# A change to a kernel

A Trainium2 kernel in Tile. Each change is traced through the code before it is run; then its result is given, and at the end why.

## The inputs

The reference program's inputs, by name, type and shape:

~~~text
x: float32 [4, 128, 64, 64]
L0_conv_pe: float32 [4096, 128]
L0_conv_norm_g: float32 [128]
L0_conv_norm_b: float32 [128]
L0_conv_conv1_w: float32 [128, 1, 3, 3]
L0_conv_conv1_b: float32 [128]
L0_conv_ca1_w: float32 [32, 128]
L0_conv_ca2_w: float32 [128, 32]
L0_conv_conv2_w: float32 [128, 1, 3, 3]
L0_conv_conv2_b: float32 [128]
L0_conv_head_w: float32 [1, 128]
L0_conv_head_b: float32 [1]
L0_conv_in_proj_w: float32 [512, 128]
L0_conv_conv1d_w: float32 [256, 4]
L0_conv_conv1d_b: float32 [256]
L0_conv_x_proj_w: float32 [40, 256]
L0_conv_dt_proj_w: float32 [256, 8]
L0_conv_dt_proj_b: float32 [256]
L0_conv_A_log: float32 [256, 16]
L0_conv_D: float32 [256]
L0_conv_out_proj_w: float32 [128, 256]
L1_attn_W_in: float32 [128, 512]
L1_attn_W_delta: float32 [256, 256]
L1_attn_W_B: float32 [256, 256]
L1_attn_W_C: float32 [256, 256]
L1_attn_W_out: float32 [256, 128]
L1_attn_A: float32 [256, 256]
L1_attn_D: float32 [256]
L1_ffn_sigma: float32 [16]
L1_ffn_phi: float32 [4096, 16]
L1_ffn_M_u: float32 [4, 3, 128, 128]
L1_ffn_M_phi_plus: float32 [4, 16, 128, 128]
L1_ffn_M_phi_minus: float32 [4, 16, 128, 128]
L1_ffn_log_weights: float32 [4]
L1_ffn_gumbel: float32 [4]
~~~

## The kernel

This version passes the check below. Parts that the changes do not touch are left out, as marked.

~~~python
from contextlib import ExitStack
import concourse.bass as bass
import concourse.tile as tile
from concourse import mybir
from concourse.masks import make_identity
from concourse._compat import with_exitstack
F32 = mybir.dt.float32
AF = mybir.ActivationFunctionType
ALU = mybir.AluOpType
PSUM = bass.MemoryType.PSUM
DRAM = bass.MemoryType.DRAM
AX = mybir.AxisListType.X
NB = 4
L = 4096
PT = 4
@with_exitstack
def layer0_front(ctx: ExitStack, tc, ident, half, w, x, xnt, permd, pqd, mud):
    nc = tc.nc
    cp = ctx.enter_context(tc.tile_pool(name="a_c", bufs=1))
    xp = ctx.enter_context(tc.tile_pool(name="a_x", bufs=1))
    sm = ctx.enter_context(tc.tile_pool(name="a_sm", bufs=2))
    pm = ctx.enter_context(tc.tile_pool(name="a_pm", bufs=6, space=PSUM))
    ps1 = ctx.enter_context(tc.tile_pool(name="a_p1", bufs=2, space=PSUM))
    def load(name, shape, src):
        t = cp.tile(shape, F32, name=name)
        nc.sync.dma_start(t, src)
        return t
    def column(name, src):
        return load(name, [src.shape[0], 1], src.unsqueeze(1))
# ... lines 30 to 37 left out
    d1 = cp.tile([128, PT, 128], F32, name="d1")
    d2 = cp.tile([128, PT, 128], F32, name="d2")
# ... lines 40 to 42 left out
    group = cp.tile([128, 32, 4], F32, name="group")
    nc.vector.memset(group, 0.25)
    nc.gpsimd.affine_select(
        out=group, in_=group, compare_op=ALU.is_ge, fill=0.0, base=0,
        pattern=[[-4, 32], [0, 4]], channel_multiplier=1,
    )
    nc.gpsimd.affine_select(
        out=group, in_=group, compare_op=ALU.is_ge, fill=0.0, base=3,
        pattern=[[4, 32], [0, 4]], channel_multiplier=-1,
    )
    ones = cp.tile([128, 128], F32, name="ones")
    nc.vector.memset(ones, 1.0)
    before = cp.tile([128, 2, 256], F32, name="before")
    nc.vector.memset(before, 1.0)
    nc.gpsimd.affine_select(
        out=before, in_=before, compare_op=ALU.is_gt, fill=0.0, base=0,
        pattern=[[128, 2], [-1, 256]], channel_multiplier=1,
    )
    index = cp.tile([128, 256], F32, name="index")
    nc.gpsimd.iota(
        index, pattern=[[1, 256]], base=0, channel_multiplier=0, allow_small_or_imprecise_dtypes=True
    )
    def bordered(name):
        t = xp.tile([128, 66, 66], F32, tag=name, name=name)
        nc.vector.memset(t[:, 0, :], 0.0)
        nc.vector.memset(t[:, 65, :], 0.0)
        nc.vector.memset(t[:, 1:65, 0:1], 0.0)
        nc.vector.memset(t[:, 1:65, 65:66], 0.0)
        return t, t[:, 1:65, 1:65]
    def conv(img, diag, taps, h, oy):
        ps = pm.tile([128, 8, 64], F32, tag="mm", name="conv")
        sum_ = sm.tile([128, 8, 64], F32, tag="conv", name="sum", bufs=3)
        for tap in range(9):
# ... lines 76 to 78 left out
            if tap < PT:
                nc.tensor.matmul(ps, diag[:, tap, :], rows, start=tap == 0, stop=tap == PT - 1)
            else:
                nc.vector.scalar_tensor_tensor(
                    sum_, rows, taps[:, tap : tap + 1], ps if tap == PT else sum_, ALU.mult, ALU.add
                )
        return sum_
    def by_patch(t, oy):
        return t.rearrange("c (py px oy ox) -> c oy py px ox", px=16, oy=4, ox=4)[:, oy]
# ... lines 88 to 90 left out
    def tokens(b):
        xs = xp.tile([128, 3 + L], F32, tag="xs", name="xs")[:, 0:L]
        nc.sync.dma_start(xs, x[b])
        yield
        st = sm.tile([128, 8, 6], F32, tag="st", name="st")
        for q in range(8):
            nc.vector.bn_stats(st[:, q, :], xs[:, bass.ts(q, 512)])
        mv = sm.tile([128, 2], F32, tag="mv", name="mv")
        nc.vector.bn_aggr(mv, st)
        yield
        gm = sm.tile([128, 1], F32, tag="gm", name="gm")
        sq = sm.tile([128, 1], F32, tag="sq", name="sq")
        same_group = group.rearrange("p a b -> p (a b)")
        gs = ps1.tile([128, 1], F32, tag="one", name="gs")
# ... lines 105 to 108 left out
        gs = ps1.tile([128, 1], F32, tag="one", name="gs")
        nc.tensor.matmul(gs, same_group, sq, start=True, stop=True)
        nc.vector.tensor_scalar(sq, gs, 1e-5, None, ALU.add)
        rs = sm.tile([128, 1], F32, tag="rs", name="rs")
        nc.gpsimd.tensor_tensor(rs, sq, half[:, 0:1], ALU.pow)
        yield
        xg, inside = bordered("xg")
# ... lines 116 to 118 left out
        xp1 = xp.tile([128, L], F32, tag="xp1", name="xp1")
# ... lines 120 to 124 left out
        x1 = xp.tile([128, 2, 16, 128], F32, tag="x1", name="x1", bufs=2)
        stx = sm.tile([128, 2, 16, 6], F32, tag="stx", name="stx")
        st1 = sm.tile([128, 2, 16, 6], F32, tag="st1", name="st1")
        mvx = sm.tile([128, 2, 16, 2], F32, tag="mvx", name="mvx")
        mv1 = sm.tile([128, 2, 16, 2], F32, tag="mv1", name="mv1")
        patches = xp1.rearrange("c (h p o) -> c h o p", h=2, o=16)
        for h in range(2):
            for oy in range(4):
                tp = pm.tile([128, 4, 128], F32, tag="mm", name="tp")
# ... lines 134 to 144 left out
        r1 = sm.tile([128, 2, 16], F32, tag="r1", name="r1")
        ve = sm.tile([128, 2, 16], F32, tag="ve", name="ve")
        nc.vector.tensor_scalar(ve, mv1[:, :, :, 1], 1e-5, None, ALU.add)
        nc.gpsimd.tensor_tensor(
            r1.rearrange("p h o -> p (h o)"), ve.rearrange("p h o -> p (h o)"), half[:, :32], ALU.pow
        )
        m1 = sm.tile([128, 2, 16], F32, tag="m1", name="m1")
        nc.vector.scalar_tensor_tensor(m1, mv1[:, :, :, 0], -1.0, r1, ALU.mult, ALU.mult)
        return xg, x1, mvx, r1, m1
    def ordered(b, xg, x1, mvx, r1, m1):
        f1, inside1 = bordered("f1")
        sums = sm.tile([128, 8], F32, tag="sums", name="sums")
# ... lines 157 to 170 left out
        mean = sm.tile([128, 1], F32, tag="mean", name="mean")
        nc.vector.tensor_reduce(mean, sums, AX, ALU.add)
        nc.vector.tensor_scalar(mean, mean, 1.0 / L, None, ALU.mult)
        hid = ps1.tile([32, 1], F32, tag="one", name="hid")
        nc.tensor.matmul(hid, ca1, mean, start=True, stop=True)
        hs = sm.tile([32, 1], F32, tag="hs", name="hs")
        nc.vector.tensor_scalar(hs, hid, 0.0, None, ALU.max)
        cap = ps1.tile([128, 1], F32, tag="one", name="cap")
        nc.tensor.matmul(cap, ca2, hs, start=True, stop=True)
        ca = sm.tile([128, 1], F32, tag="ca", name="ca")
        nc.scalar.activation(ca, cap, AF.Sigmoid)
        yield
        d2b = xp.tile([128, PT, 128], F32, tag="d2b", name="d2b")
        nc.vector.tensor_scalar(d2b, d2, ca, None, ALU.mult)
        w2b = sm.tile([128, 9], F32, tag="w2b", name="w2b")
        nc.vector.tensor_scalar(w2b, w2, ca, None, ALU.mult)
        yield
        f2 = xp.tile([128, L], F32, tag="f2", name="f2")
# ... lines 189 to 195 left out
        sc = ps1.tile([128, 2, 16], F32, tag="one", name="sc")
# ... lines 197 to 205 left out
        s1 = sm.tile([128, 2, 16], F32, tag="s1", name="s1")
        nc.scalar.activation(s1, sc, AF.Sigmoid, bias=head_b)
        s2 = sm.tile([128, 2, 16], F32, tag="s2", name="s2")
# ... lines 209 to 211 left out
        score = sm.tile([128, 2], F32, tag="score", name="score")
# ... lines 213 to 215 left out
        row = ps1.tile([128, 2, 128], F32, tag="one", name="row")
        for h in range(2):
            dg = sm.tile([128, 128], F32, tag="dg", name="dg")
            nc.vector.tensor_scalar(dg, ident, score[:, h : h + 1], None, ALU.mult)
            nc.tensor.matmul(row[:, h, :], ones, dg, start=True, stop=True)
        scores = sm.tile([128, 256], F32, tag="scores", name="scores")
        nc.vector.tensor_copy(scores, row.rearrange("p h j -> p (h j)"))
        perm = sm.tile([128, 2, 256], F32, tag="perm", name="perm")
        for h in range(2):
            more = sm.tile([128, 1], F32, tag="more", name="more")
            same = sm.tile([128, 1], F32, tag="same", name="same")
            junk = sm.tile([128, 256], F32, tag="junk", name="junk")
            mine = score[:, h : h + 1]
            nc.vector.tensor_scalar(junk, scores, mine, None, ALU.is_gt, ALU.add, accum_out=more)
            junk = sm.tile([128, 256], F32, tag="junk", name="junk")
# ... lines 231 to 236 left out
        for h in range(2):
            tp = ps1.tile([128, 2, 128], F32, tag="one", name="tp1")
            for k in range(2):
                nc.tensor.transpose(tp[:, k, :], perm[:, k, bass.ts(h, 128)], ident)
            pt = sm.tile([128, 256], F32, tag="pt", name="pt")
# ... lines 242 to 244 left out
        xn = xp.tile([128, 3 + L], F32, tag="xs", name="xn")
        nc.vector.memset(xn[:, 0:3], 0.0)
        ranked = xn[:, 3:].rearrange("c (r o) -> c o r", o=16)
        for o in range(0, 16, 2):
            ps = pm.tile([128, 2, 256], F32, tag="mm", name="ranked")
# ... lines 250 to 257 left out
    class Pieces:
        def __init__(self, pieces):
            self.pieces, self.result = pieces, None
        def go(self, n=1000):
            for _ in range(n):
                try:
                    next(self.pieces)
                except StopIteration as e:
                    self.result = self.result or e.value
                    return
    first = Pieces(tokens(0))
    first.go()
    for b in range(NB):
        rest = Pieces(ordered(b, *first.result))
        first = Pieces(tokens(b + 1)) if b + 1 < NB else Pieces(iter(()))
        first.go(1)
        for _ in range(4):
# ... lines 275 to 288 left out
NS = 16
SUB = 256
PJ = 512
@with_exitstack
def layer0_scan(ctx: ExitStack, tc, ident, w, x, xnt, permd, x2, omd, psum, following):
    nc = tc.nc
    ctx.enter_context(tc.manual_schedule())
    cp = ctx.enter_context(tc.tile_pool(name="b_c", bufs=1))
    big = ctx.enter_context(tc.tile_pool(name="b_big", bufs=2))
    sm = ctx.enter_context(tc.tile_pool(name="b_sm", bufs=1))
    wk = ctx.enter_context(tc.tile_pool(name="b_wk", bufs=3))
    dr = ctx.enter_context(tc.tile_pool(name="b_dr", bufs=2, space=DRAM))
    pa = ctx.enter_context(tc.tile_pool(name="b_pa", bufs=1, space=PSUM))
    ps_ = ctx.enter_context(tc.tile_pool(name="b_ps", bufs=1, space=PSUM))
    def load(name, shape, src):
        t = cp.tile(shape, F32, name=name)
        nc.sync.dma_start(t, src)
        return t
    def halves(name, src):
        return load(name, [128, 2], src.rearrange("(k p) -> p k", p=128))
# ... lines 309 to 318 left out
    diag = cp.tile([128, 2, 128], F32, name="diag")
    for k in range(2):
        nc.vector.tensor_scalar(diag[:, k, :], ident, dd[:, k : k + 1], None, ALU.mult)
    an = load("an", [128, 2, NS], w["A_log"].rearrange("(k p) n -> p k n", p=128))
    nc.scalar.activation(an, an, AF.Exp)
    nc.vector.tensor_scalar(an, an, -1.0, None, ALU.mult)
    ow = load("ow", [128, 2, 128], w["out_proj_w"].rearrange("(k p) c -> p k c", p=128))
    last = cp.tile([128, NS, 2], F32, name="last")
    factors = [pa.tile([128, 2, 2, SUB], F32, name=f"f{i}") for i in range(2)]
    for da in factors:
        nc.vector.memset(da[:, :, :, 0:1], 0.0)
    states = pa.tile([128, 2, 2, SUB], F32, name="states")
    def middle():
        return ps_.tile([128, 512], F32, tag="mm", name="mm")
    psum.append(middle)
    def project(b, unit, into):
        xz, dt, dx, af, bcd = into
        xin = big.tile([128, 3 + PJ], F32, tag="xin", name="xin")
        nc.sync.dma_start(xin, xnt[b][:, bass.ds(PJ * unit, 3 + PJ)])
        yield "free"
        yield "free"
        for k in range(2):
            yield "mm"
            ps = middle()
            for i in range(4):
                nc.tensor.matmul(
                    ps, taps[:, i, bass.ts(k, 128)], xin[:, bass.ds(i, PJ)], start=i == 0, stop=i == 3
                )
            yield "hold"
            yield "post"
            nc.scalar.activation(xz[:, k, :], ps, AF.Identity, bias=cb[:, k : k + 1])
        for k in range(2):
            yield "mm"
            ps = middle()
            nc.tensor.matmul(ps, win[:, bass.ts(2 + k, 128)], xin[:, 3:], start=True, stop=True)
            yield "post"
            nc.scalar.copy(xz[:, 2 + k, :], ps)
        yield "free"
        nc.scalar.activation(xz, xz, AF.Silu)
        yield "mm"
        ps = middle()
        for k in range(2):
            nc.tensor.matmul(ps[:96], xw[:, k, :], xz[:, k, :], start=k == 0, stop=k == 1)
        yield "post"
        bc = big.tile([96, PJ], F32, tag="bc", name="bc")
        nc.scalar.copy(bc, ps[:96])
        nc.sync.dma_start(bcd[0], bc[32 : 32 + NS, :])
        nc.sync.dma_start(bcd[1], bc[64 : 64 + NS, :])
        for k in range(2):
            yield "mm"
            ps = middle()
            nc.tensor.matmul(ps, dw[:, bass.ts(k, 128)], bc[0:8, :], start=True, stop=True)
            yield "post"
            nc.scalar.activation(dt[:, k, :], ps, AF.Identity, bias=db[:, k : k + 1])
        yield "free"
        nc.scalar.activation(dt, dt, AF.Softplus)
        yield "free"
        nc.gpsimd.tensor_tensor(dx, dt, xz[:, 0:2, :], ALU.mult)
        yield "free"
        yield "free"
        for i in range(PJ // SUB):
            for k in range(2):
                nc.scalar.activation(
                    af[:, i, :, k], an[:, k, :], AF.Exp, scale=dt[:, k, SUB * i : SUB * i + 1]
                )
    def output(b, unit, yg):
        yield "mm"
        ps = middle()
        for i in range(PJ // 128):
            for k in range(2):
                nc.tensor.matmul(
                    ps[:, bass.ts(i, 128)], yg[:, k, bass.ts(i, 128)], ow[:, k, :], start=k == 0, stop=k == 1
                )
        yield "post"
        ot = sm.tile([128, PJ // 128, 128], F32, tag="ot", name="ot", bufs=2)
        nc.scalar.copy(ot, ps.rearrange("p (i c) -> p i c", c=128))
        rows = omd[b].rearrange("h r o c -> (h r o) c")[bass.ts(unit, PJ)]
        nc.sync.dma_start(rows.rearrange("(i p) c -> p i c", p=128), ot)
    def put_back(b):
        def image(t, h, oy):
            return t[b].rearrange("c (y oy x) -> c y oy x", oy=4, x=64)[:, bass.ts(h, 8), oy, :]
        def load(i):
            h, oy = divmod(i, 4)
            xs = sm.tile([128, 8, 64], F32, tag="xs", name="xs", bufs=2)
            nc.sync.dma_start(xs, image(x, h, oy))
            om = sm.tile([128, 2, 4, 128], F32, tag="om", name="om", bufs=2)
            for r in range(2):
                nc.sync.dma_start(om[:, r], omd[b, r][:, bass.ts(oy, 4)])
            return xs, om
        for _ in range(3):
            yield "free"
        ahead = load(0)
        for i in range(8):
            h, oy = divmod(i, 4)
            (xs, om), ahead = ahead, load(i + 1) if i < 7 else None
            yield "free"
            yield "mm"
            ps = middle()
            for ox in range(4):
                for r in range(2):
                    nc.tensor.matmul(
                        ps[:, bass.ts(ox, 128)], om[:, r, ox, :], perm_t[:, b, r, bass.ts(h, 128)],
                        start=r == 0, stop=r == 1,
                    )
            yield "post"
            dst = xs.rearrange("c py (px ox) -> c py px ox", ox=4)
            nc.vector.tensor_tensor(
                dst, dst, ps.rearrange("c (ox py px) -> c py px ox", ox=4, px=16), ALU.add
            )
            nc.sync.dma_start(image(x2, h, oy), xs)
    units = [(b, unit) for b in range(NB) for unit in range(L // PJ)]
    pairs = NS // 2
    per = PJ // SUB * pairs
    steps = per * len(units)
    def place(j):
        return j // per, j % per // pairs, j % pairs
    def tiles():
        return (
            big.tile([128, 4, PJ], F32, tag="xz", name="xz", bufs=3),
            big.tile([128, 2, PJ], F32, tag="dt", name="dt", bufs=3),
            big.tile([128, 2, PJ], F32, tag="dx", name="dx", bufs=3),
            big.tile([128, PJ // SUB, NS, 2], F32, tag="af", name="af"),
            dr.tile([2, NS, PJ], F32, tag="bcd", name="bcd"),
        )
    def fetch(j):
        n, i, g = place(j)
        bc = wk.tile([128, 2, 2, SUB], F32, tag="bc", name="bcb", bufs=8)
        src = ready[n][4][:, 2 * g : 2 * g + 2, bass.ts(i, SUB)]
        for q in range(2):
            nc.sync.dma_start(bc[:, q], src[q].partition_broadcast(128))
        return bc
    def carry(j):
        n, i, g = place(j)
        if units[n][1] or i:
            cols = bass.ds(2 * g, NS // 2)
            af = ready[n][3]
            nc.gpsimd.tensor_tensor(af[:, i, cols, :], af[:, i, cols, :], last[:, cols, :], ALU.mult)
    def spread(j, bc):
        n, i, g = place(j)
        v = wk.tile([128, 2, 2, SUB], F32, tag="v", name="v", bufs=6)
        nc.gpsimd.tensor_tensor(
            v, ready[n][2][:, :, bass.ts(i, SUB)].unsqueeze(1).broadcast_to((128, 2, 2, SUB)),
            bc[:, 0].unsqueeze(2).broadcast_to((128, 2, 2, SUB)), ALU.mult,
        )
        if units[n][1] or i:
            nc.gpsimd.tensor_tensor(
                v[:, :, :, 0], v[:, :, :, 0], ready[n][3][:, i, 2 * g : 2 * g + 2, :], ALU.add
            )
        return v
    def lift(j):
        n, i, g = place(j)
        for a in range(2):
            for k in range(2):
                nc.scalar.activation(
                    factors[j % 2][:, a, k, 1:], ready[n][1][:, k, SUB * i + 1 : SUB * i + SUB], AF.Exp,
                    scale=an[:, k, 2 * g + a : 2 * g + a + 1],
                )
    def shared(j):
        n, i, g = place(j)
        return g in ((1, 3, 5), (1, 4))[i]
    def scan(j, v):
        n, i, g = place(j)
        flat = "p n k t -> p (n k t)"
        h = v if shared(j) else states
        nc.vector.tensor_tensor_scan(
            h.rearrange(flat), factors[j % 2].rearrange(flat), v.rearrange(flat), 0.0, ALU.mult, ALU.add
        )
        return h
    def keep(j, h):
        n, i, g = place(j)
        nc.vector.tensor_copy(last[:, 2 * g : 2 * g + 2, :], h[:, :, :, SUB - 1])
    def product(j, h, bc):
        mine = shared(j)
        p = wk.tile([128, 2, 2, SUB], F32, tag="pp" if mine else "p", name="p", bufs=2 if mine else 3)
        engine = nc.gpsimd if mine else nc.vector
        engine.tensor_tensor(p, h, bc[:, 1].unsqueeze(2).broadcast_to((128, 2, 2, SUB)), ALU.mult)
        return p
    y = {}
    def add_up(j, p):
        n, i, g = place(j)
        if g == 0:
            y[n, i] = ps_.tile([128, 2, SUB], F32, tag="y", name="y")
        t = y[n, i]
        for a in range(2):
            nc.tensor.matmul(
                t.rearrange("p k t -> p (k t)"), ident, p[:, a].rearrange("p k t -> p (k t)"),
                start=g == 0 and a == 0, stop=False, skip_group_check=True,
            )
        if g == pairs - 1:
            for k in range(2):
                nc.tensor.matmul(
                    t[:, k, :], diag[:, k, :], ready[n][0][:, k, bass.ts(i, SUB)], start=False, stop=True,
                    skip_group_check=True,
                )
    def gated(j):
        n, i, g = place(j)
        if i == 0:
            ygs[n] = big.tile([128, 2, PJ], F32, tag="yg", name="yg")
        cols = bass.ts(i, SUB)
        nc.vector.tensor_tensor(ygs[n][:, :, cols], y.pop((n, i)), ready[n][0][:, 2:4, cols], ALU.mult)
        if i == PJ // SUB - 1:
            b, unit = units[n]
            behind.append(output(b, unit, ygs.pop(n)))
            if unit == L // PJ - 1 and b < NB - 1:
                behind.append(put_back(b))
    class Work:
        def __init__(self, pieces):
            self.pieces = pieces
            self.next()
        def next(self):
            self.kind = next(self.pieces, None)
    ready, ygs, behind = {0: tiles()}, {}, []
    for _ in project(*units[0], ready[0]):
        pass
    fronts, extra, rear, holder = [], [], None, None
    ahead = [1]
    def beside(j):
        nonlocal rear, holder
        if holder:
            keep = holder.kind == "hold"
            holder.next()
            holder = holder if keep else None
        if ahead[0] < len(units) and j >= per * (ahead[0] - 1) - 9:
            ready[ahead[0]] = tiles()
            fronts.append(Work(project(*units[ahead[0]], ready[ahead[0]])))
            ahead[0] += 1
        if j == steps - 64:
            extra.append(Work(following))
        while fronts and fronts[0].kind is None:
            fronts.pop(0)
        if (rear is None or rear.kind is None) and behind:
            rear = Work(behind.pop(0))
        for work in (*fronts, rear, *extra):
            if work and work.kind == "free":
                work.next()
        for work in (*fronts, rear, *extra):
            if work and work.kind == "mm" and holder is None:
                work.next()
                holder = work
    bcs, vs, prods, states_of = {}, {}, {}, {}
    for j in range(-9, steps):
        if 0 <= j + 5 < steps:
            bcs[j + 5] = fetch(j + 5)
        if 0 <= j + 3 < steps:
            if (j + 3) % (pairs // 2) == 0:
                carry(j + 3)
            vs[j + 3] = spread(j + 3, bcs[j + 3])
        if 0 <= j + 1 < steps:
            lift(j + 1)
        if j < 0:
            beside(j)
            continue
        if j and shared(j - 1):
            prods[j - 1] = product(j - 1, states_of.pop(j - 1), bcs.pop(j - 1))
        h = scan(j, vs.pop(j))
        if j >= 2 and (j - 2) % pairs == pairs - 1:
            gated(j - 2)
        if shared(j):
            states_of[j] = h
        else:
            prods[j] = product(j, h, bcs.pop(j))
        keep(j, h)
        if j >= 3 and shared(j - 3):
            add_up(j - 3, prods.pop(j - 3))
        if j and not shared(j - 1):
            add_up(j - 1, prods.pop(j - 1))
        beside(j)
    add_up(steps - 1, prods.pop(steps - 1))
    gated(steps - 1)
    while holder or extra[0].kind or rear and rear.kind or behind:
        beside(steps)
TS = 512
NCH = L // TS
NT = TS // 128
GD = 8
VD = 4
NQ = 5
NK = 16
def spectral_weights(ctx, tc, sigma, m_u, m_plus, m_minus, log_w, gumbel, pqd, mud):
    nc = tc.nc
    cp = ctx.enter_context(tc.tile_pool(name="w_c", bufs=1))
    mp = ctx.enter_context(tc.tile_pool(name="w_m", bufs=2))
    lw = cp.tile([128, 4], F32, name="lw")
    gb = cp.tile([128, 4], F32, name="gb")
    nc.sync.dma_start(lw, log_w.partition_broadcast(128))
    nc.sync.dma_start(gb, gumbel.partition_broadcast(128))
    sig = cp.tile([128, NK], F32, name="sig")
    nc.sync.dma_start(sig, sigma.partition_broadcast(128))
    nc.vector.tensor_tensor(lw, lw, gb, ALU.add)
    top = cp.tile([128, 1], F32, name="top")
    nc.vector.tensor_reduce(top, lw, AX, ALU.max)
    nc.vector.tensor_scalar(lw, lw, top, None, ALU.subtract)
    soft = cp.tile([128, 4], F32, name="soft")
    tot = cp.tile([128, 1], F32, name="tot")
# ... lines 613 to 617 left out
    hard = cp.tile([128, 4], F32, name="hard")
    nc.vector.tensor_scalar(hard, soft, top, None, ALU.is_equal)
    seen = cp.tile([128, 1], F32, name="seen")
    free = cp.tile([128, 1], F32, name="free")
    nc.vector.tensor_copy(seen, hard[:, 0:1])
    for i in range(1, 4):
        nc.vector.tensor_scalar(free, seen, -1.0, 1.0, ALU.mult, ALU.add)
        nc.vector.tensor_tensor(hard[:, i : i + 1], hard[:, i : i + 1], free, ALU.mult)
        nc.vector.tensor_tensor(seen, seen, hard[:, i : i + 1], ALU.max)
    wt = cp.tile([128, 4], F32, name="wt")
    nc.vector.tensor_tensor(wt, hard, soft, ALU.subtract)
    nc.vector.tensor_tensor(wt, wt, soft, ALU.add)
    quarter = cp.tile([128, NK], F32, name="quarter")
    nc.vector.memset(quarter, 0.25)
    nc.gpsimd.tensor_tensor(sig, sig, quarter, ALU.pow)
    both = cp.tile([128, 4, NK], F32, name="both")
    for i in range(4):
        nc.vector.tensor_scalar(both[:, i, :], sig, wt[:, i : i + 1], None, ALU.mult)
    def branch_sums(dst, src, weight):
        for i in range(4):
            nc.scalar.activation(dst(3 - i), src(i), AF.Copy, scale=weight(i))
        for i in range(1, 4):
            nc.gpsimd.tensor_tensor(dst(3 - i), dst(3 - i), dst(4 - i), ALU.add)
    for k in range(3):
        raw = mp.tile([128, 2, 4, 128], F32, tag="raw", name="mu")[:, 0]
        nc.sync.dma_start(raw, m_u[:, k].rearrange("i d e -> d i e"))
        sums = mp.tile([128, 2, 4, 128], F32, tag="sums", name="mue")[:, 0]
        branch_sums(lambda r: sums[:, r], lambda i: raw[:, i], lambda i: wt[:, i : i + 1])
        nc.sync.dma_start(mud[:, :, k], sums)
    def fetch(k):
        raw = mp.tile([128, 2, 4, 128], F32, tag="raw", name="raw")
        nc.sync.dma_start(raw[:, 0], m_plus[:, k].rearrange("i d e -> d i e"))
        nc.sync.dma_start(raw[:, 1], m_minus[:, k].rearrange("i d e -> d i e"))
        return raw
    ahead = fetch(0)
    yield
    for k in range(NK):
        raw, ahead = ahead, fetch(k + 1) if k + 1 < NK else None
        sums = mp.tile([128, 2, 4, 128], F32, tag="sums", name="sums")
        branch_sums(lambda r: sums[:, :, r], lambda i: raw[:, :, i], lambda i: both[:, i, k : k + 1])
        pq = mp.tile([128, 2, 4, 128], F32, tag="pq", name="pq")
        nc.gpsimd.tensor_tensor(pq[:, 0], sums[:, 0], sums[:, 1], ALU.add)
        nc.gpsimd.tensor_tensor(pq[:, 1], sums[:, 0], sums[:, 1], ALU.subtract)
        for side in range(2):
            nc.sync.dma_start(pqd[k, side], pq[:, side])
        yield
def layer1_weights(nc, pool, w_in, w_delta, w_b, w_c, w_out, a_t):
    win = pool.tile([128, 512], F32, name="win")
    nc.sync.dma_start(win, w_in)
    wbd = pool.tile([128, 2, 512], F32, name="wbd")
    for t, s in ((wbd[:, :, 0:256], w_b), (wbd[:, :, 256:512], w_delta)):
        nc.sync.dma_start(t, s.rearrange("(k p) n -> p k n", p=128))
    wo = pool.tile([128, 2, 128], F32, name="wo")
    nc.sync.dma_start(wo, w_out.rearrange("(k p) n -> p k n", p=128))
    at = pool.tile([128, 2, 256], F32, name="at")
    nc.sync.dma_start(at, a_t.rearrange("(k p) d -> p k d", p=128))
    return win, wbd, w_c.rearrange("(k p) n -> p k n", p=128), wo, at
def projection(ctx, tc, ident, half, weights, x2, psum, second):
    nc = tc.nc
    first = ctx.enter_context(tc.tile_pool(name="p_1", bufs=1))
    sm = ctx.enter_context(tc.tile_pool(name="p_sm", bufs=2))
    dr = ctx.enter_context(tc.tile_pool(name="p_dr", bufs=2, space=DRAM))
    win, wbd, wc, wo, at = weights
    eps = first.tile([128, 1], F32, name="eps")
    nc.vector.memset(eps, 1e-5)
    def small():
        return sm.tile([128, 2 + TS], F32, tag="t2", name="t2", bufs=3)[:, 0:TS]
    def wide():
        return sm.tile([128, 2, TS], F32, tag="t4", name="t4", bufs=1)
    def middle():
        return psum[0]()
    def normalise(t):
        st = sm.tile([128, NT, 6], F32, tag="st", name="st")
        mv = sm.tile([128, NT, 2], F32, tag="mv", name="mv")
        for i in range(NT):
            nc.vector.bn_stats(st[:, i, :], t[:, i, :])
        for i in range(NT):
            nc.vector.bn_aggr(mv[:, i, :], st[:, i, :])
        yield "free"
        ve = sm.tile([128, NT], F32, tag="ve", name="ve")
        nc.scalar.activation(ve, mv[:, :, 1], AF.Identity, bias=eps)
        ms = sm.tile([128, NT], F32, tag="ms", name="ms")
        nc.scalar.activation(ms, mv[:, :, 0], AF.Copy, scale=-1.0)
        yield "free"
        rs = sm.tile([128, NT], F32, tag="rs", name="rs")
        nc.gpsimd.tensor_tensor(rs, ve, half[:, :NT], ALU.pow)
        nc.gpsimd.tensor_tensor(ms, ms, rs, ALU.mult)
        for _ in range(5):
            yield "free"
        for i in range(NT):
            nc.scalar.activation(
                t[:, i, :], t[:, i, :], AF.Identity, bias=ms[:, i : i + 1], scale=rs[:, i : i + 1]
            )
    def set_of(pool):
        return [pool.tile(shape, F32, name=name) for name, shape in (
            ("u", [128, 2, TS]), ("c", [128, 2, TS]), ("vf", [128, 2, 256]),
        )]
    af = first.tile([128, 2, 256], F32, name="af")
    sets = [set_of(first)]
    def tiles(n):
        if n and len(sets) < 2:
            sets.append(set_of(second[0]))
        u, c, vf = sets[n % 2]
        gate = dr.tile([128, 2, TS], F32, tag="gate", name="gate")
        delta = dr.tile([256, TS], F32, tag="delta", name="delta")
        return u, c, gate, delta, af, vf
    def project(b, ch, into):
        u, c, gate, delta, af, vf = into
        xq = small()
        nc.sync.dma_start(xq, x2[b][:, bass.ts(ch, TS)])
# ... lines 728 to 733 left out
        nc.scalar.copy(tr, tp)
        yield "free"
        tr = tr.rearrange("p (i c) -> p i c", i=NT)
        yield from normalise(tr)
# ... lines 738 to 745 left out
        for j in range(2):
# ... lines 747 to 750 left out
            nc.scalar.copy(z[:, j, :], ps)
        yield "free"
        nc.scalar.activation(z, z, AF.Silu)
        nc.sync.dma_start(gate, z)
# ... lines 755 to 770 left out
        for j in range(2):
# ... lines 772 to 793 left out
            for h in range(2):
                nc.vector.tensor_tensor(af[:, h, bass.ts(j, 128)], ps[:, 0:128], at[:, h, bass.ts(j, 128)], ALU.mult)
        yield "free"
        nc.scalar.activation(af, af, AF.Exp)
    return sm, small, wide, middle, normalise, tiles, project
@with_exitstack
def layer1(ctx: ExitStack, tc, ident, weights, work, psum, second, phi, pqd, mud, x, omd, permd, first, x2, x3, out):
    nc = tc.nc
    ctx.enter_context(tc.manual_schedule())
    wp = ctx.enter_context(tc.tile_pool(name="s_w", bufs=1))
    big = ctx.enter_context(tc.tile_pool(name="s_big", bufs=1))
    wk = ctx.enter_context(tc.tile_pool(name="s_wk", bufs=2))
    sp = ctx.enter_context(tc.tile_pool(name="s_sp", bufs=3))
    dr = ctx.enter_context(tc.tile_pool(name="s_dr", bufs=2, space=DRAM))
    pa = ctx.enter_context(tc.tile_pool(name="s_pa", bufs=1, space=PSUM))
    pm = ctx.enter_context(tc.tile_pool(name="s_pm", bufs=1, space=PSUM))
    pc = ctx.enter_context(tc.tile_pool(name="s_pc", bufs=2, space=PSUM))
    pf = ctx.enter_context(tc.tile_pool(name="s_pf", bufs=1, space=PSUM))
    sm, small, wide, middle, normalise, tiles, project = work
    psum[0] = lambda: pm.tile([128, TS], F32, tag="mm", name="mm")
    second.append(big)
    wo, at = weights[3:]
    flip = wp.tile([128, 128], F32, name="flip")
    nc.vector.memset(flip, 0.0)
    nc.gpsimd.affine_select(
        out=flip, in_=flip, compare_op=ALU.not_equal, fill=1.0, base=-127, pattern=[[1, 128]],
        channel_multiplier=1,
    )
    halos = [wp.tile([128, 2], F32, name=f"halo{i}") for i in range(2)]
    lasts = [wp.tile([128, 2, 256], F32, name=f"last{i}") for i in range(2)]
    factors = [pa.tile([128, 2, TS], F32, name=f"da{i}") for i in range(2)]
    for da in factors:
        nc.vector.memset(da[:, :, 0:1], 0.0)
    def put_back():
        b = NB - 1
        image = lambda t, h, oy: t[b].rearrange("c (y oy x) -> c y oy x", oy=4, x=64)[:, bass.ts(h, 8), oy, :]
        for h in range(2):
            for oy in range(4):
                om = wide().rearrange("p r (i c) -> p r i c", i=4)
                for r in range(2):
                    nc.sync.dma_start(om[:, r], omd[b, r][:, bass.ts(oy, 4)])
                perm = small()[:, 0:256].rearrange("p (r j) -> p r j", r=2)
                nc.sync.dma_start(perm, permd[:, b, :, bass.ts(h, 128)])
                xs = small().rearrange("c (py x) -> c py x", x=64)
                nc.sync.dma_start(xs, image(x, h, oy))
                yield "mm"
                ps = middle()
                for ox in range(4):
                    for r in range(2):
                        nc.tensor.matmul(
                            ps[:, bass.ts(ox, 128)], om[:, r, ox, :], perm[:, r, :], start=r == 0, stop=r == 1
                        )
                yield "post"
                dst = xs.rearrange("c py (px ox) -> c py px ox", ox=4)
                nc.vector.tensor_tensor(
                    dst, dst, ps.rearrange("c (ox py px) -> c py px ox", ox=4, px=16), ALU.add
                )
                nc.sync.dma_start(image(x2, h, oy), xs)
    tokens = {}
    def output(b, ch, yt, gate):
# ... lines 854 to 879 left out
        nc.scalar.copy(tk, tp)
        yield "free"
        yield from normalise(tk.rearrange("p (i c) -> p i c", i=NT))
        yield "mm"
        if ch % 2 == 0:
            tokens[b, ch // 2] = sp.tile([128, 2, 4, 128], F32, tag="tok", name="tok", bufs=6)
# ... lines 886 to 897 left out
        ut = sm.tile([128, 2 + TS], F32, tag="t2", name="ut", bufs=3)
        nc.scalar.copy(ut[:, 2:].rearrange("p (a q) -> p q a", q=2), up.rearrange("p (q a) -> p q a", q=2))
        if ch:
            nc.scalar.copy(ut[:, 0:2], halos[b % 2])
        else:
            nc.scalar.activation(ut[:, 0:2], ident[:, 0:2], AF.Copy, scale=0.0)
        nc.scalar.copy(halos[b % 2], ut[:, TS:])
# ... lines 905 to 922 left out
    partial = dr.tile([2, 4, 2, 128, TS], F32, name="partial", bufs=1)
    def block(b, blk):
        if b < NB - 2:
            tasks = [(b, blk, range(blk + 1), False, True)]
        else:
            tasks = (
                [(b, 0, [0], False, True), (b, 2, [0], False, False), (b, 3, [0], False, False)],
                [(b, 1, [0, 1], False, True), (b, 2, [1], True, False), (b, 3, [1], True, False)],
                [(b, 2, [2], True, True), (b, 3, [2], True, False)],
                [(b, 3, [3], True, True)],
            )[blk]
        add([(b, blk, [(src, range(4)) for src in srcs], *rest) for b, blk, srcs, *rest in tasks])
    def add(tasks):
        for task in tasks:
            queue.extend(
                (task, r, k, side, n)
                for r in range(2) for k in range(NK) for side in range(2) for n in range(len(task[2]))
            )
    def load(i):
        (b, blk, sources, _, _), r, k, side, which = queue[i]
        src = sources[which][0]
        if which == 0:
            segs = (0, 2) if blk == 0 else (min(blk + 1, 3), 1)
            pq = sp.tile([128, 2, 128], F32, tag="pq", name="pq", bufs=4)
            nc.sync.dma_start(pq[:, 0 : segs[1]], pqd[k, side][:, bass.ds(*segs)])
            mats[i] = pq
        lo = max(0, 512 * (blk - src) - 384)
        width = 896 if src < blk else 512
        strip = sp.tile([128, 896], F32, tag="strip", name="strip")
        start = (NK + k) * row + r if side else k * row + 1
        nc.sync.dma_start(strip[:, :width], bass.AP(phi.tensor, start + lo, [[1, 128], [1, width]]))
        strips[i] = strip, lo
    def products():
        issued = i = 0
        waiting = None
        fin = None
        xo = sofar = None
        def finish(item):
            nonlocal fin, xo, sofar
            (b, blk, sources, partly, full), r, k, side, pq, u = item
            first = 128 * sources[0][1][0] if sources[0][0] == blk else 0
            for job in [j for j in later if j[1] is u]:
                later.remove(job)
                job[2]()
            begin, end = (k, side) == (0, 0), (k, side) == (NK - 1, 1)
            cost = TS - first
            if begin:
# ... lines 970 to 972 left out
                fin = pf.tile([128, TS], F32, tag="fin", name="fin")
                if full and r == 0:
                    xo = sp.tile([128, 2 * TS], F32, tag="xo", name="xo", bufs=1)
                    nc.sync.dma_start(xo, x3[b][:, bass.ts(blk, 2 * TS)])
            for n, (c0, w) in enumerate([(0, 256), (256, 256)] if blk == 0 else [(first, TS - first)]):
                nc.tensor.matmul(
                    fin[:, bass.ds(c0, w)], pq[:, n, :], u[:, bass.ds(c0, w)],
                    start=begin and n == 0, stop=end and not partly, skip_group_check=True,
                )
            if partly and (k, side) == (NK - 1, 0):
                sofar = sp.tile([128, TS], F32, tag="conved", name="sofar")
                nc.sync.dma_start(sofar, partial[b % 2, blk, r])
            if end and partly:
                nc.tensor.matmul(fin, ident, sofar, start=False, stop=True, skip_group_check=True)
                cost += TS
            if end:
                f, o = fin, xo
                def add():
                    if full:
                        dst = o.rearrange("p (a q) -> p q a", q=2)[:, r, :]
                        nc.vector.tensor_tensor(dst, dst, f, ALU.add)
                        if r:
                            nc.sync.dma_start(out[b][:, bass.ts(blk, 2 * TS)], o)
                    else:
                        t = sp.tile([128, TS], F32, tag="conved", name="sum")
                        nc.scalar.copy(t, f)
                        nc.sync.dma_start(partial[b % 2, blk, r], t)
                later.append((now[0] + 3, "sum", add))
            return cost
        while True:
            if i >= len(queue):
                if waiting and now[0] >= waiting[1] + 3:
                    item, waiting = waiting[0], None
                    yield finish(item)
                else:
                    yield 0
                if i < len(queue):
                    start = now[0] + 5
                    while now[0] < start:
                        while issued < min(len(queue), i + 3):
                            load(issued)
                            issued += 1
                        yield 0
                continue
            while issued < len(queue) and issued < i + 3:
                load(issued)
                issued += 1
            task, r, k, side, which = queue[i]
            b, blk, sources = task[:3]
            src, js = sources[which]
            final = which == len(sources) - 1
            if which == 0:
                pq = mats.pop(i)
                ps = pc.tile([128, TS], F32, tag="conv", name="conv")
            strip, lo = strips.pop(i)
            tok = tokens[b, src]
            for j in js:
                skip = 128 * j if src == blk else 0
                c0 = 512 * (blk - src) - 128 * j + skip
                nc.tensor.matmul(
                    ps[:, skip:], tok[:, 1 - r if side else r, j, :], strip[:, bass.ds(c0 - lo, TS - skip)],
                    start=which == 0 and j == js[0], stop=final and j == js[-1],
                )
                if j < js[-1]:
                    yield TS - skip
            i += 1
            if final:
                u = sp.tile([128, TS], F32, tag="conved", name="conved")
                cols = bass.ds(first := 128 * js[0] if src == blk else 0, TS - first)
                def empty(u=u, ps=ps, cols=cols):
                    nc.scalar.copy(u[:, cols], ps[:, cols])
                later.append((now[0] + 1, u, empty))
                before, waiting = waiting, ((task, r, k, side, pq, u), now[0] + 1)
                yield TS - skip
                if before:
                    yield finish(before[0])
            else:
                yield TS - skip
    def fetch(d, ready):
        dl = wk.tile([128, VD, TS], F32, tag="dlb", name="dlb", bufs=3)
        nc.sync.dma_start(dl, ready[3][bass.ds(d, VD), :].partition_broadcast(128))
        return dl
    def carry(b, ch, d, ready):
        af, vf = ready[4:]
        last = lasts[b % 2]
        cols = bass.ds(d, 128)
        if ch:
            nc.gpsimd.tensor_tensor(af[:, :, cols], af[:, :, cols], last[:, :, cols], ALU.mult)
            nc.gpsimd.tensor_tensor(vf[:, :, cols], vf[:, :, cols], af[:, :, cols], ALU.add)
    def spread(q, d, dl, ready):
        nc.gpsimd.tensor_tensor(
            ring[:, q % NQ, :, :, 1:], ready[0][:, :, 1:].unsqueeze(1).broadcast_to((128, VD, 2, TS - 1)),
            dl[:, :, 1:].unsqueeze(2).broadcast_to((128, VD, 2, TS - 1)), ALU.mult,
        )
    def begin(q, d, ready):
        nc.scalar.copy(
            ring[:, q % NQ, :, :, 0], ready[5][:, :, bass.ds(d, VD)].rearrange("p h d -> p d h")
        )
    def lift(d, da, dl):
        for h in range(2):
            nc.scalar.activation(da[:, h, 1:], dl[:, d % VD, 1:], AF.Exp, scale=at[:, h, d : d + 1])
    def scan(k, da):
        v = ring[:, k // VD % NQ, k % VD].rearrange("p h t -> p (h t)")
        nc.vector.tensor_tensor_scan(v, da.rearrange("p h t -> p (h t)"), v, 0.0, ALU.mult, ALU.add)
    def group(q):
        first, second = (q % NQ, (q + 1) % NQ)
        ap = ring[:, first]
        steps = [list(x) for x in ap.ap]
        size = VD * 2 * TS
        def moving(h, t0, n):
            return bass.AP(
                ap.tensor, ap.offset + h * TS + t0,
                [steps[0], [(second - first) * size, 2], [2 * TS, VD], [1, n]],
            )
        return moving
    def contract(q, c, g, last):
        yd = dr.tile([130, NT, 32, GD], F32, tag="yd", name="yd", bufs=12)
        yp = {}
        moving = group(q)
        def products(i):
            if i % 2 == 0:
                yp[i // 2] = pm.tile([128, 2, GD, 32], F32, tag="mm", name="yp")
            for h in range(2):
                for p in range(4):
                    t = bass.ds(128 * i + 32 * p, 32)
                    nc.tensor.matmul(
                        yp[i // 2][bass.ts(p, 32), i % 2], c[:, h, t], moving(h, 128 * i + 32 * p, 32),
                        start=h == 0, stop=h == 1,
                    )
        def put(j):
            ye = wk.tile([128, 2, 32, GD], F32, tag="ye", name="ye")
            nc.scalar.copy(ye, yp[j].rearrange("p i d t -> p i t d"))
            nc.sync.dma_start(yd[0:128, 2 * j : 2 * j + 2], ye)
        def carried():
            if last is not None:
                for n in range(GD // VD):
                    nc.scalar.copy(
                        last[:, :, bass.ds(g * GD + n * VD, VD)].rearrange("p h d -> p d h"),
                        ring[:, (q + n) % NQ, :, :, TS - 1],
                    )
        def take(yt):
            flat = yd.rearrange("p i t d -> (p i t d)")
            for q in range(4):
                rows = flat[bass.ds(32 * q * NT * 32 * GD, 32 * (NT * 32 + 1) * GD)]
                rows = rows.rearrange("(r x) -> r x", r=32)[:, 0 : NT * 32 * GD].rearrange(
                    "r (i y) -> r i y", i=NT
                )[:, :, 0:GD]
                nc.sync.dma_start(yt[bass.ts(q, 32), :, bass.ts(g, GD)], rows)
# ... lines 1121 to 1124 left out
    def due():
        for job in [j for j in later if j[0] <= now[0]]:
            later.remove(job)
            job[2]()
    parts = [(b, ch) for b in range(NB - 2) for ch in range(NCH)]
    parts += [(b, ch) for ch in range(NCH) for b in (NB - 2, NB - 1)]
    ready = {0: first}
    dls = {}
    ring = wk.tile([128, NQ, VD, 2, TS], F32, name="ring", bufs=1)
    steps = 256 * len(parts)
    pieces = []
    side, kind = None, None
    spectral, credit = products(), 0
    def beside(n):
        if n:
            yield from output(*parts[n - 1], done.pop(n - 1), ready.pop(n - 1)[2])
        else:
            yield from put_back()
        if n + 1 < len(parts):
            ready[n + 1] = tiles(n + 1)
            yield from project(*parts[n + 1], ready[n + 1])
    done, takes = {}, []
    def fetch_y(n, d):
        for _ in range(2):
            if takes and takes[0][0] <= n - 1 or d >= 6 * GD and len(takes) > 1:
                m, take = takes.pop(0)
                if m not in done:
                    done[m] = big.tile([128, NT, 256], F32, tag="yt", name="yt", bufs=1)
                take(done[m])
    for k in range(-12, steps):
        now[0] = k
        j = k + 10
        if 0 <= j < steps and j % 128 == 0:
            carry(*parts[j // 256], j % 256, ready[j // 256])
        j = k + 6
        if 0 <= j < steps and j % VD == 0:
            spread(j // VD, j % 256, dls[j // VD], ready[j // 256])
        j = k + 1
        if 0 <= j < steps:
            lift(j % 256, factors[j % 2], dls[j // VD])
        j = k + 10
        if 0 <= j < steps and j % VD == 0:
            dls[j // VD] = fetch(j % 256, ready[j // 256])
        j = k + 2
        if 0 <= j < steps and j % VD == 0:
            begin(j // VD, j % 256, ready[j // 256])
        if k < 0:
            continue
# ... lines 1173 to 1175 left out
        if pieces:
            pieces.pop(0)()
        scan(k, factors[k % 2])
        if d % GD == GD - 1:
            more, take = contract((k - GD + 1) // VD, ready[n][1], d // GD, lasts[b % 2] if ch + 1 < NCH else None)
            pieces += more
            takes.append((n, take))
        if d == GD:
            side = beside(n)
            kind = next(side, None)
        at_step = d % GD
        if kind == "free" or (kind == "mm" and at_step == 6) or (kind == "post" and at_step == 7):
            kind = next(side, None)
        if at_step == GD - 1:
            fetch_y(n, d)
        pace = 1.4 if n < 2 * NCH else 1.7
        credit = min(credit + pace * TS, pace * TS)
        while credit > 0:
            cost = next(spectral)
            if cost == 0:
                break
            credit -= cost
    for piece in pieces:
        piece()
    while takes:
        fetch_y(len(parts), 0)
    idle = 0
    def go_on():
        nonlocal idle
        now[0] += 1
        due()
        idle = 0 if next(spectral) else idle + 1
# ... lines 1208 to 1214 left out
def conv_attn_hybrid(ctx: ExitStack, tc, w, out):
    nc = tc.nc
    const = ctx.enter_context(tc.tile_pool(name="const", bufs=1))
    dram = ctx.enter_context(tc.tile_pool(name="dram", bufs=1, space=DRAM))
    ident = const.tile([128, 128], F32, name="ident")
    make_identity(nc, ident)
    half = const.tile([128, 32], F32, name="half")
    nc.vector.memset(half, -0.5)
    x2 = dram.tile([NB, 128, L], F32, name="x2")
    x3 = dram.tile([NB, 128, L], F32, name="x3")
    x = w["x"]
    xnt = dram.tile([NB, 128, 3 + L], F32, name="xnt")
    pqd = dram.tile([NK, 2, 128, 4, 128], F32, name="pqd")
    mud = dram.tile([128, 4, 3, 128], F32, name="mud")
    permd = dram.tile([128, NB, 2, 256], F32, name="permd")
    omd = dram.tile([NB, 2, 128, 16, 128], F32, name="omd")
    layer0_front(tc, ident, half, w, x, xnt, permd, pqd, mud)
    pool = ctx.enter_context(tc.tile_pool(name="weights", bufs=1))
    weights = layer1_weights(nc, pool, *(w[k] for k in ("W_in", "W_delta", "W_B", "W_C", "W_out", "A")))
    psum, second = [], []
    work = projection(ctx, tc, ident, half, weights, x2, psum, second)
# ... lines 1236 to 1249 left out
    for to, of, n in ((0, 0, 8), (32, 8, NS), (64, 8 + NS, NS)):
# ... lines 1251 to 1260 left out
def kernel(**inputs):
# ... lines 1262 to 1265 left out
    args = {
        k: nc.dram_tensor(f"in_{k}", v.shape, mybir.dt.from_np(v.dtype), kind="ExternalInput").ap()
        for k, v in w.items()
    }
    out = nc.dram_tensor("out", (NB, 128, L), F32, kind="ExternalOutput").ap()
# ... lines 1271 to 1275 left out
~~~

## The check

Each version is built for the chip and then run in the instruction-level simulator with its race detector on. The run must end, and the outputs must be finite and agree with the reference within bounds. A version can fail by a data race, a semaphore race, a deadlock, NaN or inf, wrong values, a read of memory that it has not written, or a refusal by the build. The simulator fills memory that was never written with NaN and refuses most reads of bytes that still belong to an earlier tile. Tile gives a tile its slot at its first write; tiles of one tag take their slots in the order in which the code first writes them, while other ready work may be reordered; a deadlock over slots is found when the kernel is built.

## Change 1, to the kernel above

~~~diff
--- before.py
+++ after.py
@@ -412,6 +412,7 @@
             h, oy = divmod(i, 4)
             (xs, om), ahead = ahead, load(i + 1) if i < 7 else None
             yield "free"
+            yield "free"
             yield "mm"
             ps = middle()
             for ox in range(4):
@@ -437,8 +438,8 @@
             big.tile([128, 4, PJ], F32, tag="xz", name="xz", bufs=3),
             big.tile([128, 2, PJ], F32, tag="dt", name="dt", bufs=3),
             big.tile([128, 2, PJ], F32, tag="dx", name="dx", bufs=3),
-            big.tile([128, PJ // SUB, NS, 2], F32, tag="af", name="af"),
-            dr.tile([2, NS, PJ], F32, tag="bcd", name="bcd"),
+            big.tile([128, PJ // SUB, NS, 2], F32, tag="af", name="af", bufs=3),
+            dr.tile([2, NS, PJ], F32, tag="bcd", name="bcd", bufs=3),
         )
     def fetch(j):
         n, i, g = place(j)
@@ -486,7 +487,8 @@
         return h
     def keep(j, h):
         n, i, g = place(j)
-        nc.vector.tensor_copy(last[:, 2 * g : 2 * g + 2, :], h[:, :, :, SUB - 1])
+        engine = nc.gpsimd if shared(j) else nc.vector
+        engine.tensor_copy(last[:, 2 * g : 2 * g + 2, :], h[:, :, :, SUB - 1])
     def product(j, h, bc):
         mine = shared(j)
         p = wk.tile([128, 2, 2, SUB], F32, tag="pp" if mine else "p", name="p", bufs=2 if mine else 3)
@@ -538,7 +540,7 @@
             keep = holder.kind == "hold"
             holder.next()
             holder = holder if keep else None
-        if ahead[0] < len(units) and j >= per * (ahead[0] - 1) - 9:
+        if ahead[0] < len(units) and j >= per * (ahead[0] - 1) - 13:
             ready[ahead[0]] = tiles()
             fronts.append(Work(project(*units[ahead[0]], ready[ahead[0]])))
             ahead[0] += 1
@@ -569,15 +571,17 @@
             beside(j)
             continue
         if j and shared(j - 1):
-            prods[j - 1] = product(j - 1, states_of.pop(j - 1), bcs.pop(j - 1))
+            h = states_of.pop(j - 1)
+            keep(j - 1, h)
+            prods[j - 1] = product(j - 1, h, bcs.pop(j - 1))
         h = scan(j, vs.pop(j))
-        if j >= 2 and (j - 2) % pairs == pairs - 1:
-            gated(j - 2)
         if shared(j):
             states_of[j] = h
         else:
             prods[j] = product(j, h, bcs.pop(j))
-        keep(j, h)
+            keep(j, h)
+        if j >= 2 and (j - 2) % pairs == pairs - 1:
+            gated(j - 2)
         if j >= 3 and shared(j - 3):
             add_up(j - 3, prods.pop(j - 3))
         if j and not shared(j - 1):
~~~

### Trace

1. The diff, in order.
- `put_back`: a second `yield "free"` per image piece. Touches pacing of the `rear` work, and through `holder` the PSUM tag `mm`.
- `tiles()`: `af` in `big` goes from 2 to 3 slots (256 B more per partition). `bcd` in DRAM goes from `bufs=2` to `bufs=3`.
- `keep`: copies into `last` on gpsimd when `shared(j)`.
- `beside`: a unit's projection starts at `per * (ahead[0] - 1) - 13`, formerly -9.
- Main loop: a shared step's `keep` moves to the following iteration, before its `product`. `gated` moves after the non-shared `product` and `keep`.

2. Is the gpsimd copy legal? When `shared(j)`, `h = v`, a `wk` SBUF tile. `last` is in `cp`, also SBUF. The Trainium skill's PSUM page bars GpSimd from PSUM, and no PSUM operand appears, since `states` is used only for non-shared steps, which remain on vector. `h[:, :, :, SUB - 1]` is [128,2,2], matching `last[:, 2g:2g+2, :]`. Legal.

3. Does `carry` still see every `last` column? `carry(J)` runs in iteration J-3 for J a multiple of 4 and reads pairs kept for J-8..J-5. The latest case is J-5 with g=3, i=0, which is shared: its keep is now traced in iteration J-4, one before the read. For J=12 the sources are 4..7, and 7 (g=7) is kept at 7. The final step 511 has g=7, non-shared, so no keep is dropped. The gpsimd copy and gpsimd carry share tracked tiles, so Tile supplies the wait even across Q7 cores. Closed.

4. Can `v` be recycled too early? Iteration j creates v(j+3) while v(j-1) still awaits its keep and product: five live tiles against `bufs=6`. Closed by that count: a slot is left over. Reusing the name `h` in the new block is harmless, because `h = scan(...)` follows it.

5. Does moving `gated` disturb `y`, with one slot? The next group's first `add_up` is `add_up(J)`, in iteration J+1. `gated(J-1)` is in that same iteration and still precedes both add_up lines. Its last contributor, g=7, was added in iteration J. Closed.

6. Are three slots enough for the earlier project? Unit m starts at 16(m-1)-13 = 16(m-2)+3. Unit m-3's last read of `xz` is `gated(16(m-2)-1)` in iteration 16(m-2)+1. Live units are m-2, m-1 and m, matching `bufs=3` for xz, dt, dx and af. Unit 1 still starts at -9 and ends at 4, overlapping unit 2 (start 3) for only two calls, in its free stages. Closed.

7. Pace of a projection started at b0. The call at b0 reaches the second free. At b0+1 it reaches mm and takes `holder`. The two conv parts with `hold` take b0+1..b0+4. The gate parts are issued at b0+5 and b0+6, xw at b0+7, dw at b0+8 and b0+9. At b0+10 the holder is released and a rear work may issue. Fronts come first in `(*fronts, rear, *extra)`, so a front owns `holder` for b0+1..b0+9. Starts: unit 10 at 131 (owns 132..140), unit 11 at 147 (148..156), unit 12 at 163 (164..172).

8. Pace of `put_back`. Formerly the post step ran on to "free", the free loop advanced it to "mm", and the mm loop issued, all in one call: one piece per call. Now the free loop lands on the second "free", so a piece costs two calls.

9. Run it for batch 0. `gated(127)` in iteration 129 appends `output(7)` and `put_back(0)`. Output(7) issues at 129 and posts at 130. Put_back starts at 130, loads at 132, and reaches its first mm at 134, but unit 10 owns the holder. Piece 0 issues at 141, then 1 at 143, 2 at 145, 3 at 147. At 148 unit 11 takes the holder. Piece 4 issues at 157, 5 at 159, 6 at 161, 7 at 163. At 164 piece 7 posts and the generator ends. `rear` becomes `output(8)`, queued since 145, with kind mm; but unit 12 also reaches mm at 164 and is first in the tuple. It owns 164..172, so `output(8)` issues its matmuls only at 173.

10. Who needs output(8) sooner? `ygs[n] = big.tile([128, 2, PJ], F32, tag="yg", name="yg")` uses the pool's `bufs=2`. yg(8) is first written by `gated(135)` in iteration 137, yg(9) in 153, yg(10) by `gated(167)` in iteration 169. The third needs yg(8)'s slot, whose reader is `output(8)`, traced in iteration 173. The vector write at 169 therefore waits for a TensorE read placed four iterations later.

11. Could TensorE reach that read regardless? `layer0_scan` enters `tc.manual_schedule()`, taken here as keeping the written order. Between them, iterations 169 to 173 have TensorE `add_up` matmuls that need products made by vector, e.g. `product(170, ...)`, queued behind the blocked `gated`. The Trainium skill's VectorE queue is strict FIFO and matmuls stay in program order (its TensorE page), so neither passes the other. The cycle is vector gated(167) → output(8) matmul → add_up → later vector product → gated(167).

12. Cross-check against the earlier pacing: starts at 16(m-1)-9 put unit 10 at 135, owning 136..144. Pieces 0, 1, 2 issued at 133, 134, 135, pieces 3..7 at 145..149, and `output(8)` at 150, well before 169. The method agrees with the kernel that passes. Neither the `af` nor the `bcd` slots help, since `yg` keeps two.

13. Weighing: the moved keeps, the gpsimd copy and the moved `gated` all close. Slower `put_back`, combined with fronts at a new phase, delays `output(8)` past the first write of yg(10). That would be a slot wait on a later instruction, expected to be found as a deadlock when the kernel is built. The remaining doubt is a one-call miscount, or manual scheduling permitting reordering.

Verdict before the run: it deadlocks (chance of passing: 8 in 100).

### Result

The version deadlocked.

~~~text
DeadlockException: Deadlock detected!
Tile yg_6603 (needed by I-6604, InstTensorTensor from kernel.py::520) is waiting for a slot of tag 'yg' (without tag= or offset=, a tile's tag is its name) of pool 'b_big' (bufs=2); all of that tag's slots are held by yg_5857, yg_6235.
Tile y_6605 (needed by I-6606, InstMatmult from kernel.py::505) is waiting for a slot of tag 'y' (without tag= or offset=, a tile's tag is its name) of pool 'b_ps' (bufs=1); all of that tag's slots are held by y_6427.
If the tiles on a line above must be live at the same time, raise bufs= for their tag or give some of them another tag.
  line 1275, in kernel: with tile.TileContext(nc) as tc:
~~~

## Trying a fix

Steps 8 to 11 found this fault. The 'yg' line matches them: yg_6603, written by the `gated` multiply I-6604, finds both slots of 'b_big' held. The 'y' line is the knock-on: y_6605's matmul I-6606 waits behind y_6427. The added `yield "free"` sets it off.

~~~diff
--- before.py
+++ after.py
@@ -412,5 +412,4 @@
             h, oy = divmod(i, 4)
             (xs, om), ahead = ahead, load(i + 1) if i < 7 else None
-            yield "free"
             yield "free"
             yield "mm"
~~~

One piece per call again: after unit 10 releases `holder`, pieces 0 to 6 issue at 141 to 147, piece 7 at 157 after unit 11, and `output(8)` at 158, eleven iterations before yg(10) is written at 169. Later batches repeat with period 128. No space is added, and the early start, moved keeps and extra slots stay. What remains is a fault the build stop hid, in the gpsimd copies or in left-out lines. Chance of passing: 86 in 100.

The patched version passed the check.

The run confirms that the build finds no further slot deadlock and that the outputs agree with the reference; it does not confirm the iteration numbers, and the patched version was not run on a chip. The patch cures the fault. It gives up the second `yield "free"` in `put_back` and keeps the rest. Mending the other half instead, by going back from -13 to -9, no run tested.

## Why change 1 failed

The `y` line shows how the cycle closes. `add_up(168)` needs the only `y` slot, which the blocked `gated(167)` must read and so release. `output(8)`'s matmuls, which would free a `yg` slot, stand behind `add_up(168)` in TensorE's written order. The units are a recount, since the message names none.

The deciding rule comes from the code and the message: under `manual_schedule`, a slot's last reader may not stand behind work that waits for that slot. Before the change, pieces that took one call each kept `output(8)` ahead of that write. By the same recount neither half of the new pacing is enough alone: two calls per piece with the start at -9 would put `output(8)` at 166, and one call per piece with -13 puts it at 158. Only the second of these was run.

On a chip. The build stops while the instructions are being ordered, so no program exists and nothing reaches a chip.

The trace in hindsight. The forecast of a deadlock was right. Steps 9 and 10 decided it, and they hold: `output(8)` at 173 against the first write of the third `yg` at 169.

Step 11 closed the cycle through `product(170, ...)`. The message reports a shorter edge that the trace left out, the wait for the one `y` slot. Step 5 had the two lines in order but did not link them to the blocked `yg`.

Step 11 also assumed that manual scheduling keeps written order. The reported deadlock agrees with that, and so does the pass of the patched version, where the recount puts `output(8)` at 158.

To carry over. When a change alters the pace or start of cooperative work that shares one holder and one queue, count the iteration at which each queued reader of a slot issues, and compare it with the iteration that first writes the tile needing that slot. A reader that issues later than that write makes a deadlock where the reader's engine order or its inputs wait, directly or through other work, for that write.
